# Layer-1 entry: position matmuls spread over more PSUM banks, first layer norm done in pairs of groups, statistics buffers merged, first transpose moved earlier

A Trainium2 kernel in raw Bass, reviewed for correctness before it was run.

## The reference

~~~python
import numpy as np
import jax
import jax.numpy as jnp
def _softmax(x, axis=-1):
    return jax.nn.softmax(x, axis=axis)
def _gelu(x):
    return jax.nn.gelu(x, approximate=True)
def _silu(x):
    return jax.nn.silu(x)
def _sigmoid(x):
    return jax.nn.sigmoid(x)
def _layernorm(x, axis=-1, eps=1e-05):
    m = jnp.mean(x, axis=axis, keepdims=True)
    v = jnp.var(x, axis=axis, keepdims=True)
    return (x - m) / jnp.sqrt(v + eps)
def _scatter_add(tgt, idx, src, axis=0):
    return tgt.at[idx].add(src)
def _segment_sum(src, seg, n):
    return jax.ops.segment_sum(src, seg, n)
kernel_name = 'mk_prb_d2_jaxref_r8_fef1eb'
def setup_inputs(seed: int=0):
    np.random.seed(seed)
    _w = jnp.asarray
    def _L0_attn_setup():
        import jax, jax.numpy as jnp
        import numpy as np
        B, L, H, N = (4, 512, 128, 64)
        LN_EPS = 1e-05
        def _s4d_kernel(log_A_real, A_imag, C_re, C_im, log_dt, length):
            A = -jnp.exp(log_A_real) + 1j * A_imag
            dt = jnp.exp(log_dt)[:, None]
            dtA = dt * A
            C = C_re + 1j * C_im
            Ct = C * (jnp.exp(dtA) - 1.0) / A
            l = jnp.arange(length, dtype=jnp.float32)
            V = jnp.exp(dtA[:, :, None] * l[None, None, :])
            K = 2.0 * jnp.real(jnp.einsum('hn,hnl->hl', Ct, V))
            return K
        key = jax.random.key(seed)
        ks = jax.random.split(key, 6)
        x = jax.random.normal(ks[0], (B, L, H), dtype=jnp.float32)
        log_A_real = jnp.log(0.5 * jnp.ones((H, N), dtype=jnp.float32))
        A_imag = jnp.broadcast_to(jnp.pi * jnp.arange(N, dtype=jnp.float32), (H, N))
        C_re = jax.random.normal(ks[1], (H, N), dtype=jnp.float32) * 0.5
        C_im = jax.random.normal(ks[2], (H, N), dtype=jnp.float32) * 0.5
        u = jax.random.uniform(ks[3], (H,), dtype=jnp.float32)
        log_dt = u * (jnp.log(0.1) - jnp.log(0.001)) + jnp.log(0.001)
        D = jax.random.normal(ks[4], (H,), dtype=jnp.float32)
        ln_w = jnp.ones((H,), dtype=jnp.float32)
        ln_b = jnp.zeros((H,), dtype=jnp.float32)
        return {'x': x, 'log_A_real': log_A_real, 'A_imag': A_imag, 'C_re': C_re, 'C_im': C_im, 'log_dt': log_dt, 'D': D, 'ln_w': ln_w, 'ln_b': ln_b}
    _L0_attn_in = _L0_attn_setup()
    def _L0_ffn_setup():
        import jax, jax.numpy as jnp
        import numpy as np
        EMB_DIM = 128
        HIDDEN = int(2 / 3 * 4 * EMB_DIM)
        NUM_EXPERTS = 8
        TOP_K = 2
        B, S = (4, 128)
        key = jax.random.key(seed)
        ks = jax.random.split(key, 5)
        sc = 1.0 / np.sqrt(EMB_DIM)
        sh = 1.0 / np.sqrt(HIDDEN)
        return {'x': jax.random.normal(ks[0], (B, S, EMB_DIM), dtype=jnp.float32), 'Wg': jax.random.normal(ks[1], (NUM_EXPERTS, EMB_DIM), dtype=jnp.float32) * sc, 'W1': jax.random.normal(ks[2], (NUM_EXPERTS, HIDDEN, EMB_DIM), dtype=jnp.float32) * sc, 'W2': jax.random.normal(ks[3], (NUM_EXPERTS, HIDDEN, EMB_DIM), dtype=jnp.float32) * sc, 'W3': jax.random.normal(ks[4], (NUM_EXPERTS, EMB_DIM, HIDDEN), dtype=jnp.float32) * sh}
    _L0_ffn_in = _L0_ffn_setup()
    def _L1_attn_setup():
        import jax, jax.numpy as jnp
        import numpy as np
        OUT_DIM = 128
        key = jax.random.key(seed)
        k1, k2, k3, k4 = jax.random.split(key, 4)
        B, N, D = (4, 256, 128)
        s = 1.0 / np.sqrt(D)
        return {'x': jax.random.normal(k1, (B, N, D), dtype=jnp.float32), 'W_query': jax.random.normal(k2, (D, OUT_DIM), dtype=jnp.float32) * s, 'W_key': jax.random.normal(k3, (D, OUT_DIM), dtype=jnp.float32) * s, 'W_value': jax.random.normal(k4, (D, OUT_DIM), dtype=jnp.float32) * s}
    _L1_attn_in = _L1_attn_setup()
    def _L1_ffn_setup():
        import jax, jax.numpy as jnp
        import numpy as np
        MAX_THRESHOLD = 0.125
        key = jax.random.key(seed)
        ks = jax.random.split(key, 5)
        B, S, D, FF, E = (2, 256, 128, 512, 8)
        sd = 1.0 / np.sqrt(D)
        sf = 1.0 / np.sqrt(FF)
        return {'inputs': jax.random.normal(ks[0], (B, S, D), dtype=jnp.float32), 'Wg': jax.random.normal(ks[1], (D, E), dtype=jnp.float32) * sd, 'bg': jnp.zeros((E,), dtype=jnp.float32), 'Wt': jax.random.normal(ks[2], (D, 1), dtype=jnp.float32) * sd, 'bt': jnp.zeros((1,), dtype=jnp.float32), 'W1': jax.random.normal(ks[3], (E, D, FF), dtype=jnp.float32) * sd, 'b1': jnp.zeros((E, FF), dtype=jnp.float32), 'W2': jax.random.normal(ks[4], (E, FF, D), dtype=jnp.float32) * sf, 'b2': jnp.zeros((E, D), dtype=jnp.float32)}
    _L1_ffn_in = _L1_ffn_setup()
    _d = {'L0_attn_x': _L0_attn_in['x'], 'L0_attn_log_A_real': _L0_attn_in['log_A_real'], 'L0_attn_A_imag': _L0_attn_in['A_imag'], 'L0_attn_C_re': _L0_attn_in['C_re'], 'L0_attn_C_im': _L0_attn_in['C_im'], 'L0_attn_log_dt': _L0_attn_in['log_dt'], 'L0_attn_D': _L0_attn_in['D'], 'L0_attn_ln_w': _L0_attn_in['ln_w'], 'L0_attn_ln_b': _L0_attn_in['ln_b'], 'L0_ffn_Wg': _L0_ffn_in['Wg'], 'L0_ffn_W1': _L0_ffn_in['W1'], 'L0_ffn_W2': _L0_ffn_in['W2'], 'L0_ffn_W3': _L0_ffn_in['W3'], 'L1_attn_W_query': _L1_attn_in['W_query'], 'L1_attn_W_key': _L1_attn_in['W_key'], 'L1_attn_W_value': _L1_attn_in['W_value'], 'L1_ffn_Wg': _L1_ffn_in['Wg'], 'L1_ffn_bg': _L1_ffn_in['bg'], 'L1_ffn_Wt': _L1_ffn_in['Wt'], 'L1_ffn_bt': _L1_ffn_in['bt'], 'L1_ffn_W1': _L1_ffn_in['W1'], 'L1_ffn_b1': _L1_ffn_in['b1'], 'L1_ffn_W2': _L1_ffn_in['W2'], 'L1_ffn_b2': _L1_ffn_in['b2']}
    _x0 = _d['L0_attn_x']
    _d['L0_attn_x'] = jax.random.normal(jax.random.fold_in(jax.random.key(seed), 1), (4, 1024, 128), dtype=_x0.dtype)
    del _x0
    return _d
def reference(L0_attn_x, L0_attn_log_A_real, L0_attn_A_imag, L0_attn_C_re, L0_attn_C_im, L0_attn_log_dt, L0_attn_D, L0_attn_ln_w, L0_attn_ln_b, L0_ffn_Wg, L0_ffn_W1, L0_ffn_W2, L0_ffn_W3, L1_attn_W_query, L1_attn_W_key, L1_attn_W_value, L1_ffn_Wg, L1_ffn_bg, L1_ffn_Wt, L1_ffn_bt, L1_ffn_W1, L1_ffn_b1, L1_ffn_W2, L1_ffn_b2):
    def _L0_attn_ref(x, log_A_real, A_imag, C_re, C_im, log_dt, D, ln_w, ln_b):
        import jax, jax.numpy as jnp
        import numpy as np
        B, L, H, N = (4, 512, 128, 64)
        LN_EPS = 1e-05
        def _s4d_kernel(log_A_real, A_imag, C_re, C_im, log_dt, length):
            A = -jnp.exp(log_A_real) + 1j * A_imag
            dt = jnp.exp(log_dt)[:, None]
            dtA = dt * A
            C = C_re + 1j * C_im
            Ct = C * (jnp.exp(dtA) - 1.0) / A
            l = jnp.arange(length, dtype=jnp.float32)
            V = jnp.exp(dtA[:, :, None] * l[None, None, :])
            K = 2.0 * jnp.real(jnp.einsum('hn,hnl->hl', Ct, V))
            return K
        b, length, h = x.shape
        K = _s4d_kernel(log_A_real, A_imag, C_re, C_im, log_dt, length)
        n = 2 * length
        Xf = jnp.fft.rfft(x, n=n, axis=1)
        Kf = jnp.fft.rfft(K, n=n, axis=1)
        y = jnp.fft.irfft(Xf * Kf.T[None, :, :], n=n, axis=1)[:, :length, :]
        z = y + x * D[None, None, :]
        r = x + z
        mu = jnp.mean(r, axis=-1, keepdims=True)
        var = jnp.var(r, axis=-1, keepdims=True)
        out = (r - mu) * jax.lax.rsqrt(var + LN_EPS) * ln_w + ln_b
        return out
    def _L0_ffn_ref(x, Wg, W1, W2, W3):
        import jax, jax.numpy as jnp
        import numpy as np
        EMB_DIM = 128
        HIDDEN = int(2 / 3 * 4 * EMB_DIM)
        NUM_EXPERTS = 8
        TOP_K = 2
        B, S = (4, 128)
        gate_logits = jnp.einsum('bsd,ed->bse', x, Wg)
        top_v, top_i = jax.lax.top_k(gate_logits, TOP_K)
        mask = jnp.any(top_i[..., :, None] == jnp.arange(NUM_EXPERTS), axis=-2)
        sparse_logits = jnp.where(mask, gate_logits, -jnp.inf)
        gating = jax.nn.softmax(sparse_logits, axis=-1)
        h1 = jnp.einsum('bsd,ehd->bseh', x, W1)
        h2 = jnp.einsum('bsd,ehd->bseh', x, W2)
        hidden = jax.nn.silu(h1) * h2
        expert_out = jnp.einsum('bseh,edh->bsed', hidden, W3)
        return jnp.einsum('bsed,bse->bsd', expert_out, gating)
    def _L1_attn_ref(x, W_query, W_key, W_value):
        import jax, jax.numpy as jnp
        import numpy as np
        OUT_DIM = 128
        q = jnp.einsum('bnd,de->bne', x, W_query)
        k = jnp.einsum('bnd,de->bne', x, W_key)
        v = jnp.einsum('bnd,de->bne', x, W_value)
        sqrt_d = jnp.sqrt(jnp.asarray(OUT_DIM, dtype=jnp.float32))
        scores = jnp.einsum('bie,bje->bij', q, k) / sqrt_d
        attn = jax.nn.softmax(scores, axis=1)
        return jnp.einsum('bij,bie->bje', attn, v)
    def _L1_ffn_ref(inputs, Wg, bg, Wt, bt, W1, b1, W2, b2):
        import jax, jax.numpy as jnp
        import numpy as np
        MAX_THRESHOLD = 0.125
        x = inputs.reshape(-1, inputs.shape[-1])
        gate = jax.nn.softmax(x @ Wg + bg, axis=-1)
        thr = jax.nn.sigmoid(x @ Wt + bt) * MAX_THRESHOLD
        adapted = gate - thr
        mask = (adapted >= 0).astype(x.dtype)
        w = adapted * mask
        s = jnp.sum(w, axis=-1, keepdims=True)
        s = jnp.where(s == 0, jnp.ones_like(s), s)
        w = w / s
        h = jax.nn.gelu(jnp.einsum('td,edf->etf', x, W1) + b1[:, None, :])
        eo = jnp.einsum('etf,efd->etd', h, W2) + b2[:, None, :]
        out = jnp.einsum('te,etd->td', w, eo)
        return out.reshape(inputs.shape)
    x = L0_attn_x
    xn = _layernorm(x, axis=-1)
    x = x + _L0_attn_ref(xn, L0_attn_log_A_real, L0_attn_A_imag, L0_attn_C_re, L0_attn_C_im, L0_attn_log_dt, L0_attn_D, L0_attn_ln_w, L0_attn_ln_b) + _L0_ffn_ref(xn, L0_ffn_Wg, L0_ffn_W1, L0_ffn_W2, L0_ffn_W3)
    xn = _layernorm(x, axis=-1)
    x = x + _L1_attn_ref(xn, L1_attn_W_query, L1_attn_W_key, L1_attn_W_value) + _L1_ffn_ref(xn, L1_ffn_Wg, L1_ffn_bg, L1_ffn_Wt, L1_ffn_bt, L1_ffn_W1, L1_ffn_b1, L1_ffn_W2, L1_ffn_b2)
    return x
_drawn_inputs = setup_inputs
def setup_inputs(seed=0):
    import zlib
    import numpy as np
    out = dict(_drawn_inputs(seed))
    spreads = {'L0_attn_log_A_real': (-0.6931471824645996, 0.6),
     'L0_attn_ln_w': (1.0, 0.2),
     'L0_attn_ln_b': (0.0, 0.1),
     'L1_ffn_bg': (0.0, 0.365),
     'L1_ffn_b1': (0.0, 0.372),
     'L1_ffn_b2': (0.0, 0.1)}
    factors = {}
    for name, (base, spread) in spreads.items():
        noise = np.random.default_rng([zlib.crc32(name.encode()), seed]).standard_normal(out[name].shape)
        drawn = base * np.exp(spread * noise) if base else spread * noise
        out[name] = jnp.asarray(drawn.astype(out[name].dtype))
    for name, factor in factors.items():
        out[name] = (out[name] * factor).astype(out[name].dtype)
    return out
~~~

## The kernel before

This version passed the check below.

Parts that the change does not touch are left out, as marked.

~~~python
import math
from contextlib import ExitStack
import numpy as np
import concourse.bass as bass
from concourse import mybir
F32 = mybir.dt.float32
F32R = mybir.dt.float32r
ALU = mybir.AluOpType
ACT = mybir.ActivationFunctionType
AX = mybir.AxisListType
B, L, H = 4, 1024, 128
N = 64
P = 128
G = L // P
W = B * P
E = 8
HID0 = 341
J0 = -(-HID0 // P)
HID1 = 512
J1 = HID1 // P
LN_EPS = 1e-5
THRESHOLD = 0.125
T = G * B
NC = (2 * B * L - E) // W + E
WA, WD = 2 * HID0, J0 * P
MIN_PAIRS, MAX_PAIRS = (2 * B * L // W - 2) // 2, (NC - 3) // 2
SURE = 3 + 2 * MIN_PAIRS
assert NC % 2 == 1
GW = 10
UN1 = E * J1
QK, V1, GATE1 = 0, P, 2 * P
STAGES = 3
STEPS = 20
PAIR = 2 * STEPS + 8
EARLY = 2 * PAIR - 14 * 6
STATIC_PAIRS = MIN_PAIRS - 2
TURNS = 1 + 2 * STATIC_PAIRS + 4
PER_CHUNK = 6
SM = 8
AHEAD = 5
BATCHES = ((0, 1), (1, 3), (3, 5), (5, G))
MAGIC_ROOT = 1597463007.0
RW = P + 2
ROWS = 2 * B * L
SCALE = float(1.0 / np.sqrt(np.float32(H)))
LO = 32
NB = 10
HH = H // 2
CH = 16
HC = HH // 2
LEAD = G - 1
KC = HH // CH
C = 512
CT = C // P
M = C // P
HM = M // 2
HF = C // 2
MAGIC = 1.5 * 2.0 ** 23
MAGIC_13 = 1.5 * 2.0 ** 10
TWO_PI = 6.283185
# ... lines 61 to 72 left out
def program(nc, x, state_params, log_dt, skip, ln_w, ln_b, wg0, w0, lag_row, prefix,
            dft_fwd, dft_inv, wqk_t, wv, wg1, gate_bias, w1_1, b1, w2_1, b2, out):
    ctx = ExitStack()
    with ctx:
        def sb(name, shape, dt=F32):
            return ctx.enter_context(nc.sbuf_tensor(name, shape, dt))
        def sem(name):
            return ctx.enter_context(nc.semaphore(name))
        kernel_dram = nc.dram_tensor("kernel_dram", (H, LO, LO), F32).ap()
        gates_dram = nc.dram_tensor("gates_dram", (T, E, P), F32).ap()
        x_slots = nc.dram_tensor("x_slots", (NC * W, RW), F32).ap()
        y_rows = nc.dram_tensor("y_rows", (ROWS + W, H), F32).ap()
        w0_split = nc.dram_tensor("w0_split", (E, P, 2, WA), F32).ap()
        WCOLS = 2 * E * HID1
        SCOLS = 2 * P + GW + 6
        ws_hi = sb("ws_hi", [P, SCOLS], F32R)
        ws_lo = sb("ws_lo", [P, SCOLS], F32R)
        xn = sb("xn", [P, T, RW])
        acc = sb("acc", [P, G, W])
        gate2 = sb("gate2", [P, T])
        slot = sb("slot", [P, 2, T], mybir.dt.int32)
        pairs = sb("pairs", [P, 1], mybir.dt.int32)
        expert_of = sb("expert_of", [P, NC], mybir.dt.int32)
        ident = sb("ident", [P, P])
        stats = sb("stats", [P, 2 * B, 6])
        eps = sb("eps", [P, 1])
        bias1 = sb("bias1", [P, GW])
        vec_rows = sb("vec_rows", [P, 2, P])
        b1_sb = sb("b1_sb", [P, E * J1])
        b2_sb = sb("b2_sb", [P, E])
        mid = sb("mid", [P, 2, 2, 3, B])
        mid_mv = sb("mid_mv", [P, 2, 2, B, 2])
        mid1 = sb("mid1", [P, 3, T])
        mid1_mv = sb("mid1_mv", [P, T, 2])
        shift_col = sb("shift_col", [P, 1])
        phase = ExitStack()
        def tmp(name, shape, dt=F32):
            return phase.enter_context(nc.sbuf_tensor(name, shape, dt))
        mv = tmp("mv", [P, G * B, 2])
        rstd = tmp("rstd", [P, G * B])
        shift0 = tmp("shift0", [P, G * B])
        newton = tmp("newton", [P, G * B])
        consts = tmp("consts", [P, LO + NB + E + E * E])
        count_up = consts[:, 0:LO]
        base_lags = consts[:, LO:LO + NB]
        rev = consts[:, LO + NB:LO + NB + E]
        upto = consts[:, LO + NB + E:].rearrange("p (e f) -> p e f", e=E)
        wg0_sb = tmp("wg0_sb", [P, E])
        small = tmp("small", [P, 4, HH])
        ks = tmp("ks", [P, 24, HH])
# ... lines 123 to 215 left out
        ps = ctx.enter_context(nc.psum_tensor("ps", [P, 8, W], F32))
# ... lines 217 to 396 left out
        def _(sp):
# ... lines 398 to 402 left out
            for g in range(G):
                sp.dma_start(rows3(g), group(x, g)).then_inc(group_in[g], 16)
                if g == 1:
                    sp.dma_start(wqk_sb[:], wqk_t).then_inc(wqk_in, 16)
# ... lines 407 to 461 left out
            def chunk_loads(q, k, s, left, turn):
# ... lines 463 to 472 left out
                if turn == TURNS - 1:
                    sp.wait_ge(products_done, 2 * PAIR)
                    sp.dma_start(inv, dft_inv).then_inc(inv_in, 16)
                if isinstance(q, int) and 2 <= q < 2 + G:
                    g = q - 2
                    sp.dma_start(for_batch(acc[:, g]), group(x, g)).then_inc(group_in[g], 16)
                if turn is not None:
                    piece_load(turn)
            def piece_load(n):
                src, view, col, cols = pieces1[n]
                if n >= STAGES:
                    sp.wait_ge(w1_lo_done, n - STAGES + 1)
                sp.dma_start(view(wst1[:, n % STAGES, 0:cols]), src).then_inc(wst1_in[n % STAGES], 16)
            _, half = all_chunks(sp, chunk_loads)
            for n in range(TURNS, len(pieces1)):
# ... lines 488 to 495 left out
            def gates_store(i):
                sp.wait_ge(gates1_copied, i + 1)
                first, end = (t * B * E for t in BATCHES[i])
                sp.dma_start(gates_dram.rearrange("t e p -> (t e) p")[first:end], gates_turned[0:end - first, i]).then_inc(gates_out, 16)
                sp.wait_ge(gates_out, 16 * (i + 1))
            def gate1_load(g, e):
                src = gates_dram[bass.ds(g * B, B), e, :].partition_broadcast(P)
                sp.dma_start(gate_row1[:, e % 4, :].rearrange("p (b t) -> p b t", b=B), src).then_inc(gate1_in[e % 4], 16)
            def gate1_loads(g, batch=None, last=False):
                for e in range(E):
# ... lines 506 to 518 left out
            for k in range(B * G // 2):
# ... lines 520 to 522 left out
                sp.wait_ge(attended_done, 2 * k + 2)
                sp.dma_start(dst[b, c, r], batches[:, t:t + 2, b, 0:P]).then_inc(stored, 16)
            sp.wait_ge(stored, 16 * B * G // 2)
        @block.gpsimd
        def _(pool):
# ... lines 528 to 538 left out
            nc.gpsimd.affine_select(out=before[:], in_=before[:], compare_op=ALU.is_gt, fill=0.0, base=0,
                                    pattern=[[1, P]], channel_multiplier=-1).then_inc(ident_done, 1)
            nc.gpsimd.iota(ids(slice(0, T)), pattern=id_pattern(T), base=0, channel_multiplier=B).then_inc(ids_done, 1)
            def scatter(k, t, signal):
                nc.gpsimd.indirect_dma_start(x_slots, bass.IndirectOffsetOnAxis(ap=slot[:, k, t:t + 1], axis=0),
                                             xn[:, t], None).then_inc(signal, 16)
            halves = (slice(0, T // 2), slice(T // 2, T))
            pool.wait_ge(blanks_out, 16 * -(-NC // 2))
# ... lines 547 to 613 left out
        def _(act_e):
            copy = lambda dst, src: nc.scalar.activation(dst, src, ACT.Copy)
            def root0(half):
                t = slice(half * T // 2, (half + 1) * T // 2)
                act_e.wait_ge(stats_done, half + 1)
                nc.scalar.activation(rstd[:, t], mv[:, t, 1], ACT.Sqrt, bias=eps[:]).then_inc(root_done, 1)
            def normalise0(g):
                act_e.wait_ge(scale0_ready, g // 4 + 1)
# ... lines 622 to 625 left out
            def xt_copy(g):
                act_e.wait_ge(xt_done, g + 1)
                copy(xt[:, g % 2], ps[:, g % 2]).then_inc(xt_copied, 1)
            def spectrum_copy(n):
                c, m, part_, odd = spectrum(n)
                act_e.wait_ge(spectra_mm, n + 1)
                copy(z[:, m + HM * odd, c, part_], ps[:, n % 4]).then_inc(spectra_copied, 1)
            xt_copy(0)
            xt_copy(1)
            act_e.wait_ge(qk_mm, 1)
            copy(ws_hi[:, QK:QK + P], ps[:, 4, 0:P]).then_inc(qk_hi_done, 1)
            root0(0)
            for g in range(2, 4):
# ... lines 639 to 643 left out
            act_e.wait_ge(decay_done, 1)
            nc.scalar.activation(ks[:, 5], ks[:, 4], ACT.Tanh, scale=0.5).then_inc(trig_done, 1)
            nc.scalar.activation(ks[:, 6], ks[:, 4], ACT.Exp).then_inc(trig_done, 1)
            act_e.wait_ge(phase_done, 1)
            nc.scalar.activation(ks[:, 7], ks[:, 12], ACT.Sin, scale=TWO_PI).then_inc(trig_done, 1)
            nc.scalar.activation(ks[:, 8], ks[:, 12], ACT.Sin, scale=TWO_PI / 2).then_inc(trig_done, 1)
            for g in range(4, 6):
                normalise0(g)
            for n in range(2):
                spectrum_copy(n)
            act_e.wait_ge(counted, 1)
            copy(counts[:], ps[:, 6, 0:2 * P].rearrange("p (a t) -> p a t", a=2)).then_inc(counts_copied, 1)
            for g in range(6, G):
                normalise0(g)
# ... lines 658 to 661 left out
            act_e.wait_ge(ws_in, 32)
            copy(ws_hi[:, V1:V1 + P + GW], wsmall[:]).then_inc(ws_hi_done, 1)
            def w0_high(e):
                act_e.wait_ge(wraw_in[e % 2], 16 * (e // 2 + 1))
                if e >= 2:
                    act_e.wait_ge(w0_stored[e % 2], 16 * (e // 2))
                copy(wc[:, e % 2, 0], wraw[:, e % 2]).then_inc(w0_hi_done, 1)
            def k_copy(c):
                for half in range(2):
                    act_e.wait_ge(k_mm_done, 2 * c + half + 1)
                    if c >= 2 and half == 0:
                        act_e.wait_ge(k_stored[c % 2], 32 * (c // 2))
                    copy(k_out[:, c % 2, half], ps[0:LO, k_bank(c) + half].rearrange("p (a b) -> p a b", a=CH)).then_inc(k_copied, 1)
                act_e.wait_ge(k_copied, 2 * c + 2)
                for half in range(2):
# ... lines 677 to 683 left out
            act_e.wait_ge(phase_done, 2)
            nc.scalar.activation(base[:, 4], base[:, 0], ACT.Sin, scale=TWO_PI).then_inc(base_done, 1)
            nc.scalar.activation(base[:, 5], base[:, 0], ACT.Sin, scale=TWO_PI / 2).then_inc(base_done, 1)
            act_e.wait_ge(base_done, 3)
            nc.scalar.activation(base[:, 5], base[:, 5], ACT.Square).then_inc(base_done, 1)
# ... lines 689 to 698 left out
            for a in range(2):
                copy(k_t[:, 4 * a:4 * a + 4], ps[:, a].rearrange("p (t h) -> p t h", t=4)).then_inc(k_t_copied, 1)
            for n in range(4):
                m, odd = divmod(n, 2)
# ... lines 703 to 705 left out
            def input_high(q, s):
                act_e.wait_ge(xct_done, q + 1)
                copy(xct_hi[:, s], ps[:, 6]).then_inc(xct_hi_done, 1)
            def gate_half(q, s, j):
                f, r = width0(j), (s + j) % 2
                act_e.wait_ge(up_done, q * J0 + j + 1)
                nc.scalar.activation(act[0:f, r], ps[0:f, r], ACT.Silu).then_inc(act_done, 1)
            def output_copy(q):
                act_e.wait_ge(chunk_done, q + 1)
                nc.scalar.activation(yt[:], ps[:, 4], ACT.Identity, bias=shift_col[:]).then_inc(yt_copied, 1)
            def output(q, k, s):
                act_e.wait_ge(yt_turned, q + 1)
# ... lines 718 to 720 left out
                for t in range(4):
                    last = nc.scalar.activation(yo[:, s, t], ps[:, 5, t * P:(t + 1) * P], ACT.Identity, scale=gate_of[:, s, t:t + 1])
                last.then_inc(y_copied, 1)
            def chunk_act(q, k, s, left, turn):
# ... lines 725 to 730 left out
                    gate_half(q + 1, 1 - s, 0)
                    gate_half(q + 1, 1 - s, 1)
                if left >= 2:
                    input_high(q + 2, s)
                if turn:
                    weights_high(turn - 1)
            def weights_high(n):
                _, _, col, cols = pieces1[n]
                act_e.wait_ge(wst1_in[n % STAGES], 16 * (n // STAGES + 1))
                copy(w_hi[:, col:col + cols], wst1[:, n % STAGES, 0:cols]).then_inc(w1_hi_done, 1)
            act_e.wait_ge(rows_in, 48)
            input_high(0, 0)
            input_high(1, 1)
            gate_half(0, 0, 0)
            gate_half(0, 0, 1)
            final_chunk, half = all_chunks(act_e, chunk_act)
            output_copy(final_chunk)
            output(final_chunk, half, 0)
            def root(i, g, signal, stats_ready):
                act_e.wait_ge(stats_ready, g + 1)
                if g >= 2:
                    act_e.wait_ge(norm1_done, g - 1)
                nc.scalar.activation(mid[:, g % 2, i, 0], mid_mv[:, g % 2, i, :, 1], ACT.Sqrt, bias=eps[:]).then_inc(signal, 1)
            def normalised(dst, src, i, g, ready, signal):
                act_e.wait_ge(ready, g + 1)
                for b in range(B):
                    last = nc.scalar.activation(dst[:, b], src[:, b], ACT.Identity, bias=mid[:, g % 2, i, 2, b:b + 1],
                                                scale=mid[:, g % 2, i, 0, b:b + 1])
                last.then_inc(signal, 1)
            def gate_exp(batch):
                t = slice(BATCHES[batch][0] * B, BATCHES[batch][1] * B)
                act_e.wait_ge(gate_soft, batch + 1)
                nc.scalar.activation(gl[:, t, 0:E], gl[:, t, 0:E], ACT.Exp).then_inc(gate_exp_done, 1)
                nc.scalar.activation(gl[:, t, E:E + 1], gl[:, t, E:E + 1], ACT.Tanh, scale=0.5).then_inc(gate_exp_done, 1)
            for n in range(TURNS - 1, len(pieces1)):
                weights_high(n)
            root(0, 0, root1_done, mid_stats)
            for i in range(G):
                if i + 1 < G:
                    root(0, i + 1, root1_done, mid_stats)
                normalised(rows3(i), for_batch(ps[:, i % 4]), 0, i, norm1_ready, norm1_done)
                if i == AHEAD:
                    root(1, 0, root2_done, mid_stats2)
                    normalised(for_batch(xn1[:, 0]), rows3(0), 1, 0, norm2_ready, xn1_done)
            act_e.wait_ge(xt1_done, 1)
            copy(xt1_hi[:, 0], ps[:, 6]).then_inc(xt1_hi_done, 1)
            gate_exp(0)
            def hidden1(g):
                for u in range(UN1):
                    act_e.wait_ge(up1_done, g * UN1 + u + 1)
                    nc.scalar.activation(hid1[:, u % 4], ps[:, u % 4], ACT.Gelu_apprx_tanh, bias=b1_sb[:, u:u + 1])
                    nc.scalar.activation(hid1_hi[:, u % 4], ps[:, u % 4], ACT.Gelu_apprx_tanh,
                                         bias=b1_sb[:, u:u + 1]).then_inc(hid1_done, 1)
                    if is_at(g, u, 0, 27):
                        gate_exp(1)
                    if is_at(g, u, 2, 11):
                        gate_exp(2)
                    if is_at(g, u, 4, 11):
                        gate_exp(3)
            for g in range(G):
                hidden1(g)
            def uv_high(m):
                act_e.wait_ge(uv_mm, m + 1)
                copy(uv_dst(m, u_hi, v_hi), uv_src(m)).then_inc(uv_hi_done, 1)
            def turned_high(n):
                for a in range(2):
                    act_e.wait_ge(pt_done, 2 * n + a + 1)
                    copy(turned_dst(pt_hi, n, a), turned_src(a)).then_inc(pt_hi_done, 1)
            def softmax_exp(n):
                act_e.wait_ge(max_done, n + 1)
                nc.scalar.activation(prob[:, n % 2], ps[:, 2 * (n % 2):2 * (n % 2) + 2].rearrange("p a w -> p (a w)"), ACT.Exp,
                                     bias=sm[:, n % SM, 1:2], scale=SCALE, accum_out=sm[:, n % SM, 2:3]).then_inc(exp1_done, 1)
            def attended(k):
                act_e.wait_ge(pv_done, k + 1)
                copy(attended_t, ps[:, 6, 0:2 * P]).then_inc(pv_copied, 1)
            for m in range(4):
                uv_high(m)
# ... lines 808 to 820 left out
        def _(dve):
# ... lines 822 to 825 left out
            K = lambda i: ks[:, i]
            a_im, c_re, c_im = small[:, 1], small[:, 2], small[:, 3]
            step.mark(nc.vector.memset(eps[:], LN_EPS))
            def inverse_root(r, var, t):
                v = step.mark(nc.vector.reciprocal(r, r))
                need(v)
# ... lines 832 to 838 left out
                need(v)
            def moments0(g, signal=False):
                dve.wait_ge(group_in[g], 16)
                for t in range(g * B, (g + 1) * B):
# ... lines 843 to 850 left out
            def scale0(half):
                t = slice(half * T // 2, (half + 1) * T // 2)
                dve.wait_ge(root_done, half + 1)
                inverse_root(rstd[:, t], mv[:, t, 1], newton[:, t])
                stt(shift0[:, t], mv[:, t, 0], -1.0, rstd[:, t], mul, mul).then_inc(scale0_ready, 1)
            pair = lambda i: ks[:, i:i + 2]
            X, NN, R, PP = pair(1), pair(5), pair(7), pair(9)
# ... lines 858 to 998 left out
            R_ = lambda i: route[:, i]
# ... lines 1000 to 1036 left out
            FH, FL, AR, CTR, CTI = K(15), K(16), K(4), K(19), K(22)
# ... lines 1038 to 1117 left out
            T_ = lambda i: prod[:, i]
# ... lines 1119 to 1129 left out
            def product(i):
# ... lines 1131 to 1133 left out
                Z = lambda c, ri: z[:, m, c, ri]
                K_ = lambda kind: khat[:, m, kind].unsqueeze(1).broadcast_to((P, B, P))
# ... lines 1136 to 1192 left out
            def chunk_hidden(q, k, s, left, turn):
                first = EARLY + (turn or 0) * PER_CHUNK
                steps = range(first, min(first + PER_CHUNK, 2 * PAIR)) if turn is not None else ()
                hidden(q, s, 2)
                for i in steps[:PER_CHUNK // 2]:
                    product(i)
                if left:
                    hidden(q + 1, 1 - s, 0)
                for i in steps[PER_CHUNK // 2:]:
                    product(i)
                if left:
                    hidden(q + 1, 1 - s, 1)
                if left >= 2:
                    input_low(q + 2, s)
                if turn:
                    weights_low(turn - 1)
            def weights_low(n):
                _, _, col, cols = pieces1[n]
                dve.wait_ge(w1_hi_done, n + 1)
                tt(w_lo[:, col:col + cols], wst1[:, n % STAGES, 0:cols], w_hi[:, col:col + cols].bitcast(F32), sub).then_inc(w1_lo_done, 1)
            input_low(0, 0)
            input_low(1, 1)
            hidden(0, 0, 0)
            hidden(0, 0, 1)
            all_chunks(dve, chunk_hidden)
            def moments(src, i, g, signal):
                if g:
                    dve.wait_ge(signal, g)
                for b in range(B):
                    v = step.mark(nc.vector.bn_stats(stats[:, i * B + b], src[:, b]))
                need(v)
                for b in range(B):
                    last = nc.vector.bn_aggr(mid_mv[:, g % 2, i, b], stats[:, i * B + b])
                last.then_inc(signal, 1)
            def norm_factors(i, g, root_done_, signal):
                m, mv_ = mid[:, g % 2, i], mid_mv[:, g % 2, i]
                dve.wait_ge(root_done_, g + 1)
                inverse_root(m[:, 0], mv_[:, :, 1], m[:, 1])
                stt(m[:, 2], mv_[:, :, 0], -1.0, m[:, 0], mul, mul).then_inc(signal, 1)
            def residual(g):
                dve.wait_ge(y_done, g + 1)
                moments(for_batch(ps[:, g % 4]), 0, g, mid_stats)
            def first_sum():
                dve.wait_ge(first_y_in, 32)
                dve.wait_ge(x1_done, 1)
                for i in range(2):
                    v = step.mark(tt(rows3(0), rows3(0), for_batch(gate_row1[:, i]), add))
                    need(v)
                moments(rows3(0), 1, 0, mid_stats2)
                norm_factors(1, 0, root2_done, norm2_ready)
            def turned_high_low(g):
                dve.wait_ge(xt1_done, g + 1)
                nc.vector.tensor_copy(xt1_hi[:, g], ps[:, 6 + g % 2]).then_inc(xt1_hi_done, 1)
            def low1(g):
                dve.wait_ge(xt1_hi_done, g + 1)
                tt(xt1_lo[:, g], ps[:, 6 + g % 2], xt1_hi[:, g].bitcast(F32), sub).then_inc(xt1_lo_done, 1)
            def scale_rows(g):
                dve.wait_ge(norm1_done, g + 1)
                tt(rows3(g), rows3(g), vec_rows[:, 1].unsqueeze(1).broadcast_to((P, B, P)), mul).then_inc(scaled_done, 1)
            def layer0_sum(g):
                dve.wait_ge(scaled_done, g + 1)
                if g:
                    dve.wait_ge(second_in[g % 4], 16 * (g // 4 + (g % 4 > 0)))
                else:
                    dve.wait_ge(group_in[0], 32)
                tt(rows3(g), rows3(g), for_batch(acc[:, g]), add).then_inc(x1_done, 1)
            def unit_stats(g):
                dve.wait_ge(x1_done, g + 1)
                need(step.n)
                for b in range(B):
                    step.mark(nc.vector.bn_stats(stats[:, B + b], xn[:, g * B + b, 0:P]))
            def unit_moments(g):
                need(step.n)
                for b in range(B):
                    step.mark(nc.vector.bn_aggr(mid1_mv[:, g * B + b], stats[:, B + b]))
            def unit_factors(batch, part_):
                t = slice(BATCHES[batch][0] * B, BATCHES[batch][1] * B)
                var, r, a, c = mid1_mv[:, t, 1], mid1[:, 0, t], mid1[:, 1, t], mid1[:, 2, t]
                need(step.n)
                if part_ == 0:
# ... lines 1273 to 1283 left out
                if part_ == 1:
                    stt(c, mid1_mv[:, t, 0], -1.0, r, mul, mul).then_inc(norm2_ready, 1)
            def unit_normalise(g, batch):
                dve.wait_ge(norm2_ready, batch + 1)
                if g >= 2:
                    dve.wait_ge(xt1_done, g - 1)
                for b in range(B):
                    t = slice(g * B + b, g * B + b + 1)
                    last = ts(xn1[:, g % 2, b * P:(b + 1) * P], xn[:, g * B + b, 0:P], mid1[:, 0, t], mid1[:, 2, t], mul, add)
                last.then_inc(xn1_done, 1)
            def gate_logits(g):
                t = slice(g * B, (g + 1) * B)
# ... lines 1296 to 1309 left out
            def gate_thresholds(batch):
                gw, thr, s0, s1, dst, s0_wide, thr_wide = gate_parts(batch)
                dve.wait_ge(gate_exp_done, 2 * batch + 2)
                step.mark(nc.vector.reduce_sum(s0, gw, AX.X))
# ... lines 1314 to 1320 left out
                need(v)
                step.mark(ts(gw, gw, 0.0, None, ALU.max))
            def gate_weights(batch):
                gw, thr, s0, s1, dst, s0_wide, thr_wide = gate_parts(batch)
                need(step.n)
                v = step.mark(nc.vector.reduce_sum(s0, gw, AX.X))
                need(v)
                v = step.mark(ts(s1, s0, 0.0, None, ALU.is_equal))
                need(v)
                v = step.mark(tt(s0, s0, s1, add))
                need(v)
                v = step.mark(nc.vector.reciprocal(s0, s0))
                need(v)
                tt(dst, gw, s0_wide, mul).then_inc(gates1_done, 1)
            def gates_copy(batch):
                dve.wait_ge(gates1_turned, batch + 1)
                m = (BATCHES[batch][1] - BATCHES[batch][0]) * B * E
                nc.vector.tensor_copy(gates_turned[0:m, batch], ps[0:m, 7, 0:P]).then_inc(gates1_copied, 1)
            for n in range(TURNS - 1, len(pieces1)):
                weights_low(n)
            residual(0)
            for i in range(G):
                if i + 1 < G:
                    residual(i + 1)
                norm_factors(0, i, root1_done, norm1_ready)
                if i == 2:
                    scale_rows(0)
                    layer0_sum(0)
                if i == AHEAD:
                    first_sum()
            dve.wait_ge(biases_in, 48)
            low1(0)
            gate_logits(0)
            gate_shift(0)
            scale_rows(1)
            scale_rows(2)
            gate_thresholds(0)
            gate_weights(0)
            def weigh1(g, e):
                dve.wait_ge(gate1_in[e % 4], 16 * (2 * g + e // 4 + 1))
                dve.wait_ge(expert1_done, g * E + e + 1)
                if e == 1 and not is_first(g):
                    dve.wait_ge(join1_done, g * (E - 1))
                to = part1[:, e % 2] if e else acc[:, bass.ds(g, 1), :].rearrange("p a w -> p (a w)")
                stt(to, ps[:, down_bank(g, e)], b2_sb[:, e:e + 1], gate_row1[:, e % 4], add, mul).then_inc(part1_done, 1)
            def join1(g, e):
                a = acc[:, bass.ds(g, 1), :].rearrange("p a w -> p (a w)")
                dve.wait_ge(part1_done, g * E + e + 1)
                if e >= 2:
                    dve.wait_ge(join1_done, g * (E - 1) + e - 1)
                if e == E - 1 and not is_first(g):
                    dve.wait_ge(final_done, g)
                tt(joined1[:] if e == E - 1 else a, a, part1[:, e % 2], add).then_inc(join1_done, 1)
            def add_final(g):
                dve.wait_ge(final_done, g + 1)
                rows_ = xn[:, bass.ds(g * B, B), 0:P]
                tt(rows_, rows_, for_batch(ps[:, 6]), add).then_inc(added_done, 1)
            def next_groups(g, u):
                at = lambda g_, u_: (g, u) == (g_, u_)
                if at(0, 0): layer0_sum(1)
                if at(0, 1): unit_stats(1)
                if at(0, 2):
# ... lines 1383 to 1496 left out
            def attention_sum(k):
# ... lines 1498 to 1501 left out
                for i in range(2):
                    b, t = divmod(2 * k + i, G)
                    rows_ = xn[:, t * B + b, 0:P]
                    stt(rows_, ps[:, 7, i * P:(i + 1) * P], sm[:, (2 * k + i) % SM, 3:4], rows_, mul, add).then_inc(attended_done, 1)
            def turned_low(n):
                for a in range(2):
# ... lines 1508 to 1529 left out
        def _(pe):
            mm = nc.tensor.matmul
            def three(dst, a_hi, a_lo, b_hi, b_lo, first=True, last=True):
                mm(dst, a_lo, b_hi, start=first, stop=False)
                mm(dst, a_hi, b_lo, start=False, stop=False)
                return mm(dst, a_hi, b_hi, start=False, stop=last)
            pe.wait_ge(ident_done, 1)
            pe.wait_ge(wg0_in, 16)
            mm(ps[:, 4, P:P + E], ones[:], wg0_sb[:], start=True, stop=True).then_inc(wsum_done, 1)
            def logits(g):
                pe.wait_ge(xt_copied, g + 1)
# ... lines 1541 to 1544 left out
            for g in range(G):
# ... lines 1546 to 1549 left out
                if g == 1:
                    pe.wait_ge(wqk_in, 16)
                    mm(ps[:, 4, 0:P], wqk_sb[:, 0], wqk_sb[:, 1], start=True, stop=True).then_inc(qk_mm, 1)
                if g >= 1:
                    logits(g - 1)
# ... lines 1555 to 1579 left out
            for a in range(2):
                mm(ps[:, 7, 0:T * E + E], counts[:, a], prefix_sb[:, a], start=(a == 0), stop=False)
            mm(ps[:, 7, 0:T * E], before[:], chosen, start=False, stop=True).then_inc(ranked, 1)
            spectra(range(3, 16))
            for c in range(KC):
# ... lines 1585 to 1665 left out
            def logits1(g):
                pe.wait_ge(xt1_lo_done, g + 1)
                for b in range(B):
                    c = slice(b * P, (b + 1) * P)
                    o = ps[:, 6 + g % 2, b * GW:(b + 1) * GW]
                    w = slice(GATE1, GATE1 + GW)
                    last = three(o, xt1_hi[:, g, c], xt1_lo[:, g, c], ws_hi[:, w], ws_lo[:, w])
                last.then_inc(logits1_done, 1)
            def turn1(g):
                pe.wait_ge(xn1_done, g + 1)
                if g >= 2:
                    pe.wait_ge(logits1_read, g - 1)
                for b in range(B):
                    last = nc.tensor.transpose(ps[:, 6 + g % 2, b * P:(b + 1) * P], xn1[:, g % 2, b * P:(b + 1) * P], ident[:])
                last.then_inc(xt1_done, 1)
            def gates_turn(batch):
                pe.wait_ge(gates1_done, batch + 1)
                flat = gates[:].rearrange("p t e -> p (t e)")
                first, end = (t * B * E for t in BATCHES[batch])
                nc.tensor.transpose(ps[0:end - first, 7, 0:P], flat[:, first:end], ident[:]).then_inc(gates1_turned, 1)
            def positions(g):
                c, t = divmod(g, CT)
                if g >= 4:
                    pe.wait_ge(norm1_done, g - 3)
                for m in range(HM):
                    if g == 0:
                        pe.wait_ge(products_done, PAIR * (m + 1))
                    for part_ in range(2):
                        last = mm(ps[:, g % 4], inv[:, m, part_, t * P:(t + 1) * P], z[:, m + HM * (t // 2), c, part_],
                                  start=(m == 0 and part_ == 0), stop=(m == HM - 1 and part_ == 1))
                last.then_inc(y_done, 1)
            pe.wait_ge(inv_in, 16)
            pe.wait_ge(ws_lo_done, 1)
            for g in range(G):
                positions(g)
            turn1(0)
            logits1(0)
            def up1(g, u):
                xh, xl = (t[:, bass.ds(g, 1), :].rearrange("p a w -> p (a w)") for t in (xt1_hi, xt1_lo))
                w = slice(u * P, (u + 1) * P)
                three(ps[:, u % 4], w_hi[:, w], w_lo[:, w], xh, xl).then_inc(up1_done, 1)
            def down1(g, u):
                e, j = divmod(u, J1)
                pe.wait_ge(hid1_lo_done, g * UN1 + u + 1)
                w = slice(E * HID1 + u * P, E * HID1 + (u + 1) * P)
                last = three(ps[:, down_bank(g, e)], w_hi[:, w], w_lo[:, w], hid1_hi[:, u % 4], hid1_lo[:, u % 4],
                             first=(j == 0), last=(j == J1 - 1))
                if j == J1 - 1:
                    last.then_inc(expert1_done, 1)
            def turn_out(g):
                pe.wait_ge(join1_done, (g + 1) * (E - 1))
                for b in range(B):
                    last = nc.tensor.transpose(ps[:, 6, b * P:(b + 1) * P], joined1[:, b * P:(b + 1) * P], ident[:])
                last.then_inc(final_done, 1)
            def next_groups(g, u):
                at = lambda g_, u_: (g, u) == (g_, u_)
                if at(0, 0): gates_turn(0)
                if at(0, 10):
                    pe.wait_ge(gates1_copied, 1)
# ... lines 1725 to 1747 left out
                if at(3, 27): logits1(6)
                if at(3, 30): turn1(7)
                if at(4, 5): logits1(7)
                if at(4, 18): gates_turn(3)
            read_ahead = {1: 3, 2: 5, 4: 7}
            def experts1(g, last=False):
                for u in range(UN1):
                    if u + 3 < UN1 or not last:
                        up1(g + (u + 3) // UN1, (u + 3) % UN1)
                    down1(g, u)
                    if u == 9 and g:
                        if g in read_ahead:
                            pe.wait_ge(logits1_read, read_ahead[g])
                        if g >= 2:
                            pe.wait_ge(added_done, g - 1)
                        turn_out(g - 1)
                    next_groups(g, u)
            pe.wait_ge(w1_lo_done, len(pieces1))
            pe.wait_ge(norm1_done, G)
            for u in range(3):
                up1(0, u)
            for g in range(G):
                experts1(g, last=(g == G - 1))
            pe.wait_ge(gates1_copied, len(BATCHES))
            def uv(m):
                b, i = uv_piece(m)
                if m in (1, 2):
                    pe.wait_ge(part1_done, G * E - 2 + m)
                elif m == 3:
                    pe.wait_ge(uv_lo_done, 1)
                elif m in (4, 5):
                    pe.wait_ge(uv_lo_done, m)
                elif m >= 5:
                    pe.wait_ge(attended_done, 2 * (m - 5))
                src = uv_src(m)
                cols = slice(b * P, (b + 1) * P)
                if i < 2:
                    w = slice(QK, QK + P)
                    gr = slice(4 * i, 4 * i + 4)
                    last = three(src.rearrange("p (t j) -> p t j", t=4), ws_hi[:, w], ws_lo[:, w],
                                 xt1_hi[:, gr, cols], xt1_lo[:, gr, cols])
                else:
                    w = slice(V1, V1 + P)
                    for t in range(4):
                        gr = 4 * (i - 2) + t
                        last = three(src[:, t], xt1_hi[:, gr, cols], xt1_lo[:, gr, cols], ws_hi[:, w], ws_lo[:, w])
                last.then_inc(uv_mm, 1)
            def scores(n):
# ... lines 1796 to 1855 left out
def kernel(**inputs):
# ... lines 1857 to 1860 left out
    aps = {n: nc.dram_tensor(n, a.shape, F32, kind="ExternalInput").ap() for n, a in arrays.items()}
    out = nc.dram_tensor("out", (B, L, H), F32, kind="ExternalOutput").ap()
# ... lines 1863 to 1899 left out
~~~

## The change

The change shortens the hand-over from the layer-0 expert chunks to layer 1. The inverse-DFT matmuls for groups 0 to 6 each get their own PSUM bank through `POSITION_BANK`, so the tensor engine no longer waits for a normalise before each of groups 4, 5 and 6. Roots and Newton steps run once per pair of groups over `mid1` and `mid1_mv`, which replace `mid` and `mid_mv`. The second norm and transpose of group 0 move ahead of the last position group, and the wait for all normalises moves to the first `up1` that needs it.

~~~diff
--- before.py
+++ after.py
@@ -36,9 +36,9 @@
 STATIC_PAIRS = MIN_PAIRS - 2
 TURNS = 1 + 2 * STATIC_PAIRS + 4
 PER_CHUNK = 6
 SM = 8
-AHEAD = 5
+POSITION_BANK = (0, 1, 2, 3, 4, 5, 7, 3)
 BATCHES = ((0, 1), (1, 3), (3, 5), (5, G))
 MAGIC_ROOT = 1597463007.0
 RW = P + 2
 ROWS = 2 * B * L
@@ -99,10 +99,8 @@
         bias1 = sb("bias1", [P, GW])
         vec_rows = sb("vec_rows", [P, 2, P])
         b1_sb = sb("b1_sb", [P, E * J1])
         b2_sb = sb("b2_sb", [P, E])
-        mid = sb("mid", [P, 2, 2, 3, B])
-        mid_mv = sb("mid_mv", [P, 2, 2, B, 2])
         mid1 = sb("mid1", [P, 3, T])
         mid1_mv = sb("mid1_mv", [P, T, 2])
         shift_col = sb("shift_col", [P, 1])
         phase = ExitStack()
@@ -745,37 +743,41 @@
             gate_half(0, 0, 1)
             final_chunk, half = all_chunks(act_e, chunk_act)
             output_copy(final_chunk)
             output(final_chunk, half, 0)
-            def root(i, g, signal, stats_ready):
-                act_e.wait_ge(stats_ready, g + 1)
-                if g >= 2:
-                    act_e.wait_ge(norm1_done, g - 1)
-                nc.scalar.activation(mid[:, g % 2, i, 0], mid_mv[:, g % 2, i, :, 1], ACT.Sqrt, bias=eps[:]).then_inc(signal, 1)
-            def normalised(dst, src, i, g, ready, signal):
-                act_e.wait_ge(ready, g + 1)
+            def root(first, end, signal, stats_ready, n):
+                t = slice(first * B, end * B)
+                act_e.wait_ge(stats_ready, n)
+                nc.scalar.activation(mid1[:, 0, t], mid1_mv[:, t, 1], ACT.Sqrt, bias=eps[:]).then_inc(signal, 1)
+            def normalised(dst, src, g, ready, n, signal):
+                act_e.wait_ge(ready, n)
                 for b in range(B):
-                    last = nc.scalar.activation(dst[:, b], src[:, b], ACT.Identity, bias=mid[:, g % 2, i, 2, b:b + 1],
-                                                scale=mid[:, g % 2, i, 0, b:b + 1])
+                    t = slice(g * B + b, g * B + b + 1)
+                    last = nc.scalar.activation(dst[:, b], src[:, b], ACT.Identity, bias=mid1[:, 2, t], scale=mid1[:, 0, t])
                 last.then_inc(signal, 1)
+            def pair_normalised(i):
+                for g in (2 * i, 2 * i + 1):
+                    normalised(rows3(g), for_batch(ps[:, POSITION_BANK[g]]), g, norm1_ready, i + 1, norm1_done)
             def gate_exp(batch):
                 t = slice(BATCHES[batch][0] * B, BATCHES[batch][1] * B)
                 act_e.wait_ge(gate_soft, batch + 1)
                 nc.scalar.activation(gl[:, t, 0:E], gl[:, t, 0:E], ACT.Exp).then_inc(gate_exp_done, 1)
                 nc.scalar.activation(gl[:, t, E:E + 1], gl[:, t, E:E + 1], ACT.Tanh, scale=0.5).then_inc(gate_exp_done, 1)
-            for n in range(TURNS - 1, len(pieces1)):
-                weights_high(n)
-            root(0, 0, root1_done, mid_stats)
-            for i in range(G):
-                if i + 1 < G:
-                    root(0, i + 1, root1_done, mid_stats)
-                normalised(rows3(i), for_batch(ps[:, i % 4]), 0, i, norm1_ready, norm1_done)
-                if i == AHEAD:
-                    root(1, 0, root2_done, mid_stats2)
-                    normalised(for_batch(xn1[:, 0]), rows3(0), 1, 0, norm2_ready, xn1_done)
-            act_e.wait_ge(xt1_done, 1)
-            copy(xt1_hi[:, 0], ps[:, 6]).then_inc(xt1_hi_done, 1)
-            gate_exp(0)
+            for i in range(G // 2):
+                if i == 2:
+                    act_e.wait_ge(norm1_done, 1)
+                    root(0, 1, root2_done, mid_stats2, 1)
+                    normalised(for_batch(xn1[:, 0]), rows3(0), 0, norm2_ready, 1, xn1_done)
+                root(2 * i, 2 * i + 2, root1_done, mid_stats, 2 * i + 2)
+                if i == 0:
+                    for n in range(TURNS - 1, len(pieces1)):
+                        weights_high(n)
+                if i == 2:
+                    act_e.wait_ge(xt1_done, 1)
+                    copy(xt1_hi[:, 0], ps[:, 6]).then_inc(xt1_hi_done, 1)
+                if i == 3:
+                    gate_exp(0)
+                pair_normalised(i)
             def hidden1(g):
                 for u in range(UN1):
                     act_e.wait_ge(up1_done, g * UN1 + u + 1)
                     nc.scalar.activation(hid1[:, u % 4], ps[:, u % 4], ACT.Gelu_apprx_tanh, bias=b1_sb[:, u:u + 1])
@@ -1214,33 +1216,35 @@
             input_low(1, 1)
             hidden(0, 0, 0)
             hidden(0, 0, 1)
             all_chunks(dve, chunk_hidden)
-            def moments(src, i, g, signal):
-                if g:
-                    dve.wait_ge(signal, g)
+            def moments(src, i, g, n, signal):
+                if n:
+                    dve.wait_ge(signal, n)
                 for b in range(B):
                     v = step.mark(nc.vector.bn_stats(stats[:, i * B + b], src[:, b]))
                 need(v)
                 for b in range(B):
-                    last = nc.vector.bn_aggr(mid_mv[:, g % 2, i, b], stats[:, i * B + b])
+                    last = nc.vector.bn_aggr(mid1_mv[:, g * B + b], stats[:, i * B + b])
                 last.then_inc(signal, 1)
-            def norm_factors(i, g, root_done_, signal):
-                m, mv_ = mid[:, g % 2, i], mid_mv[:, g % 2, i]
-                dve.wait_ge(root_done_, g + 1)
-                inverse_root(m[:, 0], mv_[:, :, 1], m[:, 1])
-                stt(m[:, 2], mv_[:, :, 0], -1.0, m[:, 0], mul, mul).then_inc(signal, 1)
+            def norm_factors(first, end, root_done_, n, signal):
+                t = slice(first * B, end * B)
+                dve.wait_ge(root_done_, n)
+                inverse_root(mid1[:, 0, t], mid1_mv[:, t, 1], mid1[:, 1, t])
+                stt(mid1[:, 2, t], mid1_mv[:, t, 0], -1.0, mid1[:, 0, t], mul, mul).then_inc(signal, 1)
             def residual(g):
                 dve.wait_ge(y_done, g + 1)
-                moments(for_batch(ps[:, g % 4]), 0, g, mid_stats)
+                moments(for_batch(ps[:, POSITION_BANK[g]]), 0, g, g, mid_stats)
+            def pair_factors(i):
+                norm_factors(2 * i, 2 * i + 2, root1_done, i + 1, norm1_ready)
             def first_sum():
                 dve.wait_ge(first_y_in, 32)
                 dve.wait_ge(x1_done, 1)
                 for i in range(2):
                     v = step.mark(tt(rows3(0), rows3(0), for_batch(gate_row1[:, i]), add))
                     need(v)
-                moments(rows3(0), 1, 0, mid_stats2)
-                norm_factors(1, 0, root2_done, norm2_ready)
+                moments(rows3(0), 1, 0, 0, mid_stats2)
+                norm_factors(0, 1, root2_done, 1, norm2_ready)
             def turned_high_low(g):
                 dve.wait_ge(xt1_done, g + 1)
                 nc.vector.tensor_copy(xt1_hi[:, g], ps[:, 6 + g % 2]).then_inc(xt1_hi_done, 1)
             def low1(g):
@@ -1335,24 +1339,29 @@
             def gates_copy(batch):
                 dve.wait_ge(gates1_turned, batch + 1)
                 m = (BATCHES[batch][1] - BATCHES[batch][0]) * B * E
                 nc.vector.tensor_copy(gates_turned[0:m, batch], ps[0:m, 7, 0:P]).then_inc(gates1_copied, 1)
+            residual(0)
+            residual(1)
+            pair_factors(0)
             for n in range(TURNS - 1, len(pieces1)):
                 weights_low(n)
-            residual(0)
-            for i in range(G):
-                if i + 1 < G:
-                    residual(i + 1)
-                norm_factors(0, i, root1_done, norm1_ready)
-                if i == 2:
-                    scale_rows(0)
-                    layer0_sum(0)
-                if i == AHEAD:
-                    first_sum()
+            residual(2)
+            scale_rows(0)
+            layer0_sum(0)
+            residual(3)
+            pair_factors(1)
+            first_sum()
+            residual(4)
+            residual(5)
+            pair_factors(2)
+            residual(6)
+            low1(0)
+            residual(7)
             dve.wait_ge(biases_in, 48)
-            low1(0)
             gate_logits(0)
             gate_shift(0)
+            pair_factors(3)
             scale_rows(1)
             scale_rows(2)
             gate_thresholds(0)
             gate_weights(0)
@@ -1684,26 +1693,29 @@
                 first, end = (t * B * E for t in BATCHES[batch])
                 nc.tensor.transpose(ps[0:end - first, 7, 0:P], flat[:, first:end], ident[:]).then_inc(gates1_turned, 1)
             def positions(g):
                 c, t = divmod(g, CT)
-                if g >= 4:
-                    pe.wait_ge(norm1_done, g - 3)
+                if g == G - 1:
+                    pe.wait_ge(norm1_done, 4)
                 for m in range(HM):
                     if g == 0:
                         pe.wait_ge(products_done, PAIR * (m + 1))
                     for part_ in range(2):
-                        last = mm(ps[:, g % 4], inv[:, m, part_, t * P:(t + 1) * P], z[:, m + HM * (t // 2), c, part_],
+                        last = mm(ps[:, POSITION_BANK[g]], inv[:, m, part_, t * P:(t + 1) * P], z[:, m + HM * (t // 2), c, part_],
                                   start=(m == 0 and part_ == 0), stop=(m == HM - 1 and part_ == 1))
                 last.then_inc(y_done, 1)
             pe.wait_ge(inv_in, 16)
             pe.wait_ge(ws_lo_done, 1)
-            for g in range(G):
+            for g in range(G - 1):
                 positions(g)
             turn1(0)
+            positions(G - 1)
             logits1(0)
             def up1(g, u):
                 xh, xl = (t[:, bass.ds(g, 1), :].rearrange("p a w -> p (a w)") for t in (xt1_hi, xt1_lo))
                 w = slice(u * P, (u + 1) * P)
+                if is_at(g, u, 0, 3):
+                    pe.wait_ge(norm1_done, G)
                 three(ps[:, u % 4], w_hi[:, w], w_lo[:, w], xh, xl).then_inc(up1_done, 1)
             def down1(g, u):
                 e, j = divmod(u, J1)
                 pe.wait_ge(hid1_lo_done, g * UN1 + u + 1)
@@ -1762,9 +1774,8 @@
                             pe.wait_ge(added_done, g - 1)
                         turn_out(g - 1)
                     next_groups(g, u)
             pe.wait_ge(w1_lo_done, len(pieces1))
-            pe.wait_ge(norm1_done, G)
             for u in range(3):
                 up1(0, u)
             for g in range(G):
                 experts1(g, last=(g == G - 1))
~~~

## The check

The check is the build for the chip, then a run in the instruction-level simulator with its race detector on. The run must end, and the outputs must be finite and agree with the reference within bounds. The ways it can end:

A. it passes
B. a data race: two accesses to the same memory (SBUF, PSUM or DRAM) that nothing orders, a PSUM bank conflict among them
C. a semaphore race: a wait that different increments can meet, or an increment or clear that is not ordered with a wait and can change what the wait sees
D. deadlock or hang: instructions wait on each other for ever, whether the build finds the cycle, the simulator stops, or the run times out
E. NaN or inf turns up in an output or on the way
F. wrong values: finite, but they differ from the reference by more than the check allows
G. a read of memory that was never written or still holds another tile's data, or an access out of bounds
H. the build refuses the kernel: no space, an operand or instruction that the hardware rules do not allow, or a check of the builder such as low-precision accumulation
I. the chip stops the program with an error

## The review, before the run

**PSUM banks, in PE order.** PE now runs `positions(0..6)`, `turn1(0)`, `positions(7)`, `logits1(0)`, then `up1(0, 0..2)`.

- Banks 0 to 2 are reused by `up1(0, 0..2)`. `positions(7)` has already waited `pe.wait_ge(norm1_done, 4)`, which covers the ACT reads of groups 0 to 3. The DVE `bn_stats` reads come before those through `mid_stats`, `root1_done` and `norm1_ready`. Safe.
- Bank 3 is rewritten by `positions(7)` after the same wait. `up1(0, 3)` then waits `norm1_done >= G`. Safe.
- The first `down1` and the later uses of bank 7 come after that wait, because `experts1` calls `up1(0, 3)` before `down1(0, 0)`. Safe.
- Bank 6: `turn1(0)` waits `xn1_done`, and `logits1(0)` waits `xt1_lo_done`. Safe.

The entry side is weaker. Banks 4 and 5 belong to the layer-0 expert output until the end. ACT's last work there is `output_copy(final_chunk)`, which reads `ps[:, 4]`, and `output(final_chunk, half, 0)`, which reads `ps[:, 5, t * P:(t + 1) * P]`.

Bank 4 should be covered, since PE has to wait on `yt_copied` before it transposes `yt`.

Bank 5 is different. ACT reads it after `yt_turned`, that is, after PE's own last transpose, and reports the read through `y_copied`. PE then reaches `positions(5)` with only `inv_in`, `ws_lo_done` and `products_done` behind it.

- The products end at turn 13 (12 + 14·6 = 96 = 2·PAIR), before the last output.
- `inv` is loaded after those products.
- Neither wait carries news of the final ACT reads.

The old code had `pe.wait_ge(norm1_done, g - 3)` for g ≥ 4 and first used bank 5 in `down1`, after `norm1_done >= G`. Both came after the output in ACT order. The new condition `if g == G - 1` removes that edge for groups 4, 5 and 6. A wait on the last `y_copied` in the unshown PE chunk code would close the gap, but a normal slot-reuse wait there would cover only the previous chunk.

In time the twenty matmuls of groups 0 to 4 probably outlast four 128-column activations, so values would likely be right. An ordering check would still object. The Trainium skill's PSUM page says accesses by different engines to one bank and quadrant must be semaphore-guarded.

**Semaphore counts.** `root(2i, 2i+2)` waits `mid_stats >= 2i + 2`, and `residual(g)` increments it once per group. `root1_done` and `norm1_ready` reach 4, matching `i + 1`. `norm1_done` still reaches 8. `norm2_ready` is still 1 after `first_sum`, as `unit_normalise` expects.

**Deadlock.**
- `first_sum` needs ACT at i = 2, which needs `norm1_ready >= 2` and then `mid_stats2 >= 1`, which `first_sum` raises before it waits.
- `residual(4..6)` needs no PE wait on DVE.
- `low1(0)` needs the copy after `root(4, 6)`, whose `mid_stats >= 6` is met earlier.
- `gate_exp(0)` waits on `gate_shift(0)`, which precedes `pair_factors(3)`.
- No cycle is visible.

**`mid1` and `mid1_mv` reuse.** Group 0's second norm overwrites columns 0 to 3 after `norm1_done >= 1`. Later `unit_factors` writes follow `scale_rows` and `layer0_sum` of the same groups. `stats` reuse is guarded by `dve.wait_ge(signal, n)`. Slices are eight columns wide with matching shapes.

**Aliasing.** `xn1[:, 0]` is now written while `positions(4..6)` may run, and `xt1_hi[:, 0]` and `xt1_lo[:, 0]` while `positions(7)` may run. If any of them shares bytes with what those matmuls read of `z` or `inv`, that is a second unordered pair. The allocations are not shown.

**Numerics.** The same Newton root runs on wider slices, and the epsilon is unchanged.

Least trusted: `positions(5)` writing bank 5 against the final chunk's `output`.

A 0.31, B 0.58, C 0.02, D 0.04, E 0.01, F 0.02, G 0.01, H 0.01, I 0.00

Forecast: B

## The result

The version failed with a data race.

~~~text
PsumBankConflict: PSUM bank conflict (core 0): PE WRITE(ps) and the earlier Activation READ(ps) both use PSUM bank 5, partitions 0-31, and nothing orders them: the earlier instruction is Activation instruction #285 and engine PE is only synchronized with Activation instructions through #281. Two engines may not access one 2048-byte PSUM bank within the same 32-partition quadrant at the same time, reads included and whether or not their bytes overlap (here partitions 0-127 on Activation and 0-127 on PE): the bank is one single-ported RAM per partition and the hardware does not arbitrate. On trn2 the NEFF runs to completion and NRT reports TRAINIUM_NC_ERROR_TYPE_PSUM_COLLISION (NRT_EXEC_COMPLETED_WITH_ERR, code 1004), a colliding read can return corrupted data and a colliding Activation or DVE write is mostly dropped; measured for every pairing of a PE write, an Activation read or write and a DVE read or write in one block, clean across quadrants and across banks. Order the two with a semaphore wait, or put them on different banks. (neuron-cc's scheduler fences such pairs, in a pass concourse does not run; Tile serializes the accesses to each PSUM bank.)
Prior Instruction I-2210 : ACT Activation out=[dt.float32@yo_set+384:[[1024, 128], [1, 128]]] in=[dt.float32@ps_set+2944:[[4096, 128], [1, 128]], 0, dt.float32@gate_of_set+3:[[8, 128], [1, 1]], 0] func=ActivationFunctionType.Identity  update:S[y_copied]++1
Current Instruction I-7389 :  PE Matmult out=[dt.float32@ps_set+2560:[[4096, 128], [1, 512]]] in=[dt.float32@z_set+1024:[[8192, 128], [1, 512]], dt.float32@prod_set+2176:[[4096, 128], [1, 128]]] start_tensor_calc=True stop_tensor_calc=False tile_size=(128, 128) tile_position=(0, 0) 
~~~

## The repair

A later version passed the same check. Against the failing version:

~~~diff
--- before.py
+++ after.py
@@ -1688,18 +1688,20 @@
                     last = nc.tensor.transpose(ps[:, 6 + g % 2, b * P:(b + 1) * P], xn1[:, g % 2, b * P:(b + 1) * P], ident[:])
                 last.then_inc(xt1_done, 1)
             def gates_turn(batch):
                 pe.wait_ge(gates1_done, batch + 1)
                 flat = gates[:].rearrange("p t e -> p (t e)")
                 first, end = (t * B * E for t in BATCHES[batch])
                 nc.tensor.transpose(ps[0:end - first, 7, 0:P], flat[:, first:end], ident[:]).then_inc(gates1_turned, 1)
             def positions(g):
                 c, t = divmod(g, CT)
+                if g == 4:
+                    pe.wait_ge(y_copied, final_chunk + 1)
                 if g == G - 1:
                     pe.wait_ge(norm1_done, 4)
                 for m in range(HM):
                     if g == 0:
                         pe.wait_ge(products_done, PAIR * (m + 1))
                     for part_ in range(2):
                         last = mm(ps[:, POSITION_BANK[g]], inv[:, m, part_, t * P:(t + 1) * P], z[:, m + HM * (t // 2), c, part_],
                                   start=(m == 0 and part_ == 0), stop=(m == HM - 1 and part_ == 1))
                 last.then_inc(y_done, 1)
~~~

## Why

**The two instructions.** The message names an Activation read of `ps_set+2944`. A row of `ps` holds 4096 elements and a bank holds 512, so bank 5 starts at 2560, and 2944 is column 384 of it. That is `ps[:, 5, t * P:(t + 1) * P]` with t = 3, the last of the four activations in `output`, and it carries the `y_copied` increment. The destination `yo_set+384` and the scale `gate_of_set+3` fit s = 0, as in `output(final_chunk, half, 0)`.

The PE write starts at `ps_set+2560` with `start_tensor_calc=True`. Its moving operand is `z_set+1024`. A row of `z` holds 8192 elements, so 1024 is index c = 1 with m = 0 and part 0. The weight offset `prod_set+2176` is 2048 + 128, which fits t = 1. With CT = 4, c = 1 and t = 1 give g = 5. This is the first matmul of `positions(5)`, whose bank is `POSITION_BANK[5]` = 5.

**Why nothing orders them.** In PE program order, `positions(5)` stands behind `inv_in`, `ws_lo_done`, the `products_done` waits of group 0, and whatever the chunk loop waited for.
- The products are DVE work, and the load of `inv` waits for those products. Neither tells PE that ACT has finished its last output.
- That output starts only after `act_e.wait_ge(yt_turned, q + 1)`, so ACT reads bank 5 after PE's own last turn of `yt`. By then PE may already be past the chunk loop.

The tool says PE is ordered only through Activation instruction #281, and the read is #285. The four activations of `output` would be #282 to #285, which makes #281 probably the `output_copy` that PE waits on before turning `yt`. This numbering is an inference.

**What the change removed.** Before it, `positions` used banks `g % 4`, that is 0 to 3 only. From g = 4 it also waited with `pe.wait_ge(norm1_done, g - 3)`. ACT raises `norm1_done` after `output(final_chunk, half, 0)` in its own order, so that wait also put PE behind the final output.

The change gave groups 4, 5 and 6 the banks 4, 5 and 7, and kept a `norm1_done` wait only under `if g == G - 1`. The removed wait looked like protection for a bank reused after four groups, but it was also an edge behind the layer-0 output. After the change, the first PE waits on later ACT work are in `turn1(0)` and `positions(7)`, both behind `positions(5)`.

**The repair.** It adds, at g = 4, `pe.wait_ge(y_copied, final_chunk + 1)`. Each `output` raises `y_copied` once, on its last activation, and chunks 0 to `final_chunk` make `final_chunk + 1` increments. The wait is therefore met only when the final output's last read of bank 5 is complete, and `positions(5)` follows it in PE order. This is a real ordering on the engine instruction that does the read, so it cures the race and does not just quiet the checker.

No other line changes. The pairing of groups, the merged `mid1` buffers, the early `turn1(0)` and the `norm1_done` wait moved into `up1` all stay as they were, and the repaired version passed.

**Not settled.** The wait stands before `positions(4)`, although the tool reported only bank 5. Placing it at g = 5 might be enough (not run). Whether bank 7 in `positions(6)` would also have been reported without the wait is not shown either.

## On a chip

It can do harm on a chip: the Trainium skill's PSUM page says a PE write and a ScalarE read in the same bank and quadrant at the same time are not arbitrated, raise the collision error 1004, and can return wrong data to the reader. The code puts twenty matmuls of groups 0 to 4 between PE's last turn and this write, so a real overlap would need ACT to be late. Nothing run shows how often that happens.

## The review in hindsight

The review was right, down to `positions(5)` against the final chunk's `output`. The deciding step followed the last reader of bank 5. It saw that "ACT reads it after `yt_turned`, that is, after PE's own last transpose, and reports the read through `y_copied`". It then listed `inv_in`, `ws_lo_done` and `products_done` as the visible waits before the write, saw that the products and the load of `inv` carry no news of that read, and saw that the deleted `norm1_done` wait for g ≥ 4 had been an edge behind it.

It judged bank 4 covered by `yt_copied`, which agrees with the tool reaching bank 5 before it objected.

One statement went beyond the code: that the old kernel "first used bank 5 in `down1`" depends on `down_bank`, whose definition is not printed. The conclusion did not need it, since all that code follows `norm1_done >= G`.

The second suspicion, aliasing of `xn1` or `xt1_hi` with `z` or `inv`, did not materialise. The repaired version keeps that order and passed.

## What to carry to other kernels

When a change spreads work over more PSUM banks and drops the waits for bank reuse, list for each newly used bank the last access by every other engine in the previous phase, and find the wait that puts the new writer behind each of them. A wait that seems to protect one buffer can also be the only edge that orders two phases. An engine that hands data to another and goes on is not ordered behind that other's read: here PE turned `yt` into bank 5 and then needed `y_copied` before writing the bank again.
